# WKV time mixing, then shared and top-two routed expert layers

A Trainium2 kernel in raw Bass, and a series of changes to it. Each change is traced through the code, then its result is given.

Sixteen tiles of 128 tokens pass through `turns`, which every engine stream walks in the same order. From turn `LAG` on, the shared expert of an earlier tile `j` runs beside the time mixing of tile `i`. `load_x1` brings residual rows into one half of `sb1`, `accumulate` adds the gated shared-expert sum on `dve`, and `store_acc` writes the rows out. After thirteen such tiles, 39 slots of gathered rows are computed, and stored by `store_y` through the same two halves, and the last combines add them to the output. Engines and DMAs are ordered against one another by semaphores that count upward: 1 for each compute step and 16 for each DMA.

## The inputs

The reference program's inputs, by name, type and shape:

~~~text
x: float32 [16, 128, 512]
ctx_2048: float32 [16, 128, 512]
L0_xattn_w: float32 [512]
L0_xattn_u: float32 [512]
L0_ffn_gate_w: float32 [8, 512]
L0_ffn_expert_gate_w: float32 [8, 256, 512]
L0_ffn_expert_up_w: float32 [8, 256, 512]
L0_ffn_expert_down_w: float32 [8, 512, 256]
L0_ffn_shared_gate_w: float32 [1024, 512]
L0_ffn_shared_up_w: float32 [1024, 512]
L0_ffn_shared_down_w: float32 [512, 1024]
L0_ffn_shared_expert_gate_w: float32 [1, 512]
~~~

## The kernel

This version passes the check below. Parts that the changes do not touch are left out, as marked.

~~~python
from contextlib import ExitStack
import concourse.bass as bass
from concourse import mybir
F32, F16, I32, U32 = mybir.dt.float32, mybir.dt.float16, mybir.dt.int32, mybir.dt.uint32
ALU, ACT, AX = mybir.AluOpType, mybir.ActivationFunctionType, mybir.AxisListType
ds = bass.ds
P = 128
B, T, H = 16, 128, 512
E, IE, IS, TOPK = 8, 256, 1024, 2
HC = H // P
IC = IE // P
SU = IS // IE
NSLOT = (TOPK * B * T + E * (P - 1)) // P
GUW, DW = HC * 2 * IE, IC * H
UW = GUW + DW
LAG = 5
NX = LAG + 1
SH1 = 13
SPLIT0 = 3
XS = 1024.0
EPS = 1e-5
RN = E + 1
SHARED, ROUTER = E, E + 1
S_GU, S_D, TANH, KAPPA, YINV = range(5)
HI_LO = [(0, 0), (0, 1), (1, 0)]
WKV0 = E * UW
SH0 = WKV0 + 4 * 2 * H
N_EXP = SU * SH1
N_TAIL = N_EXP + NSLOT
COMB1, COMB2 = 6, 12
TOP_STEPS, GATE_STEPS, NORM_STEPS, SCALE_STEPS = 5, 1, 4, 10
CONSTS, WKVC = 12, 6
RT_EXP, RT_MASK = 2, 5
def wait_from(eng, sem, value):
    if not (isinstance(value, int) and value <= 0):
        eng.wait_ge(sem, value)
def span(ap, start, n):
    return ap[:, start:start + n] if isinstance(start, int) else ap[:, ds(start, n)]
def rows(dram, t):
    return dram[t * P:(t + 1) * P, :] if isinstance(t, int) else dram[ds(t * P, P), :]
def turns(eng, turn):
    turn(0)
    with eng.Fori(1, SPLIT0) as i:
        turn(i)
    turn(SPLIT0, shared_split=0)
    turn(SPLIT0 + 1, shared_split=2)
    turn(LAG, j=0, e=0)
    with eng.Fori(LAG + 1, LAG + E - 1) as i:
        turn(i, j=i - LAG, e=i - LAG)
    with eng.Fori(LAG + E - 1, B - 1) as i:
        turn(i, j=i - LAG)
    turn(B - 1, j=B - 1 - LAG)
class Link:
    def __init__(self, eng, sem):
        self.eng, self.sem, self.n = eng, sem, 0
    def __call__(self, ins):
        self.n += 1
        ins.then_inc(self.sem, 1)
        self.eng.wait_ge(self.sem, self.n)
def build(nc, x, ctx_t, wu, wr, wgu, wd, out):
    ctx = ExitStack()
    with ctx:
        def sb(name, shape, dt=F32):
            return ctx.enter_context(nc.sbuf_tensor(name, shape, dt))
        def bank(name):
            return ctx.enter_context(nc.psum_tensor(name, [P, 512], F32))
        def sems(names):
            return [ctx.enter_context(nc.semaphore(n)) for n in names.split()]
        x1_dram = nc.dram_tensor("x1_rows", (B * T, H), F32).ap()
        xn_dram = nc.dram_tensor("xn_rows", (B * T, H), F32).ap()
        acc_dram = nc.dram_tensor("acc_rows", (B * T, H), F32).ap()
        y_dram = nc.dram_tensor("expert_rows", (NSLOT * P, H), F32).ap()
        ids_dram = nc.dram_tensor("slot_tokens", (NSLOT * P, 1), I32).ap()
        wall = sb("wall", [P, SH0 + SU * UW])
        wall16 = wall[:, :].bitcast(F16)
        xt = sb("xt", [P, NX * 2 * H], F16)
        xb, cb = sb("xb", [P, 2 * H]), sb("cb", [P, 2 * H])
        kb, yb, xnb = sb("kb", [P, H]), sb("yb", [P, H]), sb("xnb", [P, H])
        growth, decay = sb("growth", [P, HC * T]), sb("decay", [P, HC * T])
        th = [sb(f"th{i}", [P, IE]) for i in range(2)]
        hb = [sb(f"hb{i}", [P, IE]) for i in range(2)]
        hx = [sb(f"hx{i}", [P, 2 * IE], F16) for i in range(2)]
        sb1 = sb("sb1", [P, 2 * H])
        ident, ones, tri = sb("ident", [P, P]), sb("ones", [P, P]), sb("tri", [P, P])
        wkvc, wu_sb = sb("wkvc", [P, 8, HC]), sb("wu_sb", [P, 2 * HC])
        wr_raw, wr_hl = sb("wr_raw", [P, HC * RN]), sb("wr_hl", [P, 2, HC * RN], F16)
        st6, mv, nrm = sb("st6", [P, 2, 6]), sb("mv", [P, 2, 2]), sb("nrm", [P, 2, 4])
        mhalf, warm = sb("mhalf", [P, 1]), sb("warm", [P, 1])
        ssq, scw, scf, sci = sb("ssq", [P, 2 * SU]), sb("scw", [P, 2]), sb("scf", [P, 9]), sb("sci", [P, 9], I32)
        scl = sb("scl", [P, (E + 2) * 5])
        lgt, mx8, ix8 = sb("lgt", [P, RN]), sb("mx8", [P, 8]), sb("ix8", [P, 8], U32)
        sg = sb("sg", [P, 1])
        lga, mxa, ixa = sb("lga", [P, B * E]), sb("mxa", [P, B * TOPK]), sb("ixa", [P, B * TOPK])
        gate, w12 = sb("gate", [P, B]), sb("w12", [P, TOPK, B])
        posi, toki = sb("posi", [P, TOPK, B], I32), sb("toki", [P, B], I32)
        eidi, idsi = sb("eidi", [P, NSLOT], I32), sb("idsi", [P, NSLOT], I32)
        idx = [sb(f"idx{i}", [P, 1], I32) for i in range(2)]
        iota8, iotaj, restart = sb("iota8", [P, E]), sb("iotaj", [P, NSLOT]), sb("restart", [P, E * B])
        gy = sb("gy", [P, 2])
        def taken(n, at=[0]):
            at[0] += n
            return cb[:, at[0] - n:at[0]]
        r_d, r_m, r_one0, r_one1, r_mask = taken(B * E), taken(B * TOPK), taken(B * E), taken(B * E), taken(B * E)
        r_tot, r_incl, r_pos, r_prod = growth[:, 0:128], growth[:, 128:256], growth[:, 256:384], growth[:, 384:512]
        r_sum, r_inv, r_posf = taken(B), taken(B), taken(TOPK * B)
        r_cnt, r_tiles, r_end, r_off = taken(E).bitcast(I32), taken(E), taken(E), taken(E)
        r_cmp, r_eid = taken(NSLOT * E), taken(NSLOT)
        ids_back, ids_float = yb[0:NSLOT, 0:P].bitcast(I32), yb[0:NSLOT, P:2 * P]
        xg = [xb[:, 0:H], xb[:, H:2 * H]]
        xe = [kb[:, :].bitcast(F16), xnb[:, :].bitcast(F16)]
        KT, YT, XT, LG = bank("KT"), bank("YT"), bank("XT"), bank("LG")
        GU = [bank("GU0"), bank("GU1")]
        HT, DN = bank("HT"), bank("DN")
        small_ld, x_ld, e_ld, s1_ld = sems("small_ld x_ld e_ld s1_ld")
        sh_ld = sems("sh_ld0 sh_ld1 sh_ld2 sh_ld3")
        x1_st, xn_st, acc_st, y_st, out_st = sems("x1_st xn_st acc_st y_st out_st")
        consts, tables, tables_act = sems("consts tables tables_act")
        stat1, agg1, norm1, k_rdy, k_t, kp1, kp2, exps, v1, v2 = sems(
            "stat1 agg1 norm1 k_rdy k_t kp1 kp2 exps v1 v2")
        scans, nd, rcp, ymul, y_rdy, y_t, x1_rdy, stat2, agg2, norm2 = sems(
            "scans nd rcp ymul y_rdy y_t x1_rdy stat2 agg2 norm2")
        xn_rdy, xn_t, x_hi, x_lo, logits, lg_rdy, gate_tanh, top, gated = sems(
            "xn_rdy xn_t x_hi x_lo logits lg_rdy gate_tanh top gated")
        gu, tanh, a1, h_rdy, h_t, h_hi, h_lo, dn, dn_free = sems("gu tanh a1 h_rdy h_t h_hi h_lo dn dn_free")
        sq, sq_sum, sq_red, scale_step, w_hi, w_ws, w_lo = sems("sq sq_sum sq_red scale_step w_hi w_ws w_lo")
        rt, rt_exp, rt_sums, rt_pos, ids_zero, ids_zst, scattered, ids_ld, ids_f, ids_t, ids_rdy = sems(
            "rt rt_exp rt_sums rt_pos ids_zero ids_zst scattered ids_ld ids_f ids_t ids_rdy")
        gather = sems("gather0 gather1")
        idx_rdy, g_t, g_hi, g_lo, y_rdy_e = sems("idx_rdy g_t g_hi g_lo y_rdy_e")
        cgather, acc_ld = sems("cgather0 cgather1"), sems("acc_ld0 acc_ld1")
        comb1, comb2, wr_lo, gyr, waited = sems("comb1 comb2 wr_lo gyr waited")
        def wkv(t, r, n=1):
            if isinstance(t, int):
                return wall[:, WKV0 + ((t % 2) * 4 + r) * H:WKV0 + ((t % 2) * 4 + r + n) * H]
            return wall[:, ds((t % 2) * (4 * H) + (WKV0 + r * H), n * H)]
        def combine_row(t, r):
            a = WKV0 + ((t % 2) * 4 + r) * H
            return wall[:, a:a + H]
        def part(buf, t):
            return buf[:, (t % 2) * H:(t % 2 + 1) * H] if isinstance(t, int) else buf[:, ds((t % 2) * H, H)]
        def xt_row(t, lo):
            return span(xt, (t % NX) * (2 * H) + lo * H, H)
        def split(base, off, n):
            return wall16[:, 2 * base + off:2 * base + off + n] if isinstance(base, int) \
                else wall16[:, ds(base * 2 + off, n)]
        def gate_up(base, lo, c, n=1):
            return split(base, lo * GUW + c * 2 * IE, n * 2 * IE)
        def down(base, lo, c, n=1):
            return split(base, 2 * GUW + lo * DW + c * H, n * H)
        def scale(row, k):
            return span(scl, row * 5 + k, 1)
        def sh_base(s):
            return SH0 + s * UW
        def unit_no(j):
            return SU * j if not isinstance(j, int) or j < SH1 else N_TAIL + SU * (j - SH1)
        def sum_no(j):
            return j if not isinstance(j, int) or j < SH1 else j + NSLOT
        def plain(eng):
            eng.sem_inc(waited, 1)
        block = ctx.enter_context(nc.Block())
        @block.sync
        def _(sp):
            def load(t):
                wait_from(sp, y_rdy, t - 1)
                plain(sp)
                wait_from(sp, x_ld, t * 32)
                plain(sp)
                wait_from(sp, x1_st, (t - 1) * 16)
                plain(sp)
                sp.dma_start(part(xb, t), rows(x, t)).then_inc(x_ld, 16)
                sp.dma_start(part(cb, t), rows(ctx_t, t)).then_inc(x_ld, 16)
            def store_x1(t):
                sp.wait_ge(x1_rdy, t + 1)
                plain(sp)
                sp.dma_start(rows(x1_dram, t), part(xb, t)).then_inc(x1_st, 16)
            def store_xn(t):
                sp.wait_ge(xn_rdy, t + 1)
                plain(sp)
                sp.dma_start(rows(xn_dram, t), xnb[:]).then_inc(xn_st, 16)
            def load_x1(j):
                wait_from(sp, s1_ld, j * 16)
                plain(sp)
                sp.wait_ge(x1_st, (j + 1) * 16)
                plain(sp)
                wait_from(sp, acc_st, (j - 1) * 16)
                plain(sp)
                sp.dma_start(part(sb1, j), rows(x1_dram, j)).then_inc(s1_ld, 16)
            def store_acc(j):
                sp.wait_ge(dn_free, sum_no(j) + 1)
                plain(sp)
                sp.dma_start(rows(acc_dram, j), part(sb1, j)).then_inc(acc_st, 16)
            def load_expert(e):
                base = (e + 1) * UW
                wait_from(sp, e_ld, e * 32)
                plain(sp)
                sp.wait_ge(w_lo, SU + e)
                plain(sp)
                src = (wgu[e], wd[e]) if isinstance(e, int) else tuple(
                    w[ds(e, 1), :, :].rearrange("a p n -> (a p) n") for w in (wgu, wd))
                sp.dma_start(span(wall, base, GUW), src[0]).then_inc(e_ld, 16)
                sp.dma_start(span(wall, base + GUW, DW), src[1]).then_inc(e_ld, 16)
            sp.dma_start(wu_sb[:], wu).then_inc(small_ld, 16)
            sp.dma_start(wr_raw[:], wr).then_inc(small_ld, 16)
# ... lines 204 to 210 left out
            sp.dma_start(ids_dram.rearrange("(j p) a -> j (p a)", p=P),
                         yb[0:NSLOT, 0:P].bitcast(I32)).then_inc(ids_zst, 16)
            def turn(i, j=None, e=None, shared_split=None):
                if e is not None:
                    load_expert(e)
                if j is not None:
                    if not (isinstance(j, int) and j == 0):
                        store_acc(j - 1)
                    load_x1(j)
                if not (isinstance(i, int) and i == 0):
                    store_x1(i - 1)
                    store_xn(i - 1)
                    if not (isinstance(i, int) and i == B - 1):
                        load(i + 1)
            turns(sp, turn)
            store_acc(B - LAG - 1)
            store_x1(B - 1)
            store_xn(B - 1)
            load_x1(B - LAG)
            sp.wait_ge(y_rdy, B)
            load_expert(E - 1)
            for j in range(B - LAG, SH1):
                if j > B - LAG:
                    load_x1(j)
                if j < SH1 - 1:
                    store_acc(j)
            sp.wait_ge(scattered, TOPK * B * 16)
            sp.wait_ge(rt_pos, 1)
            sp.dma_start(ids_back, ids_dram.rearrange("(j p) a -> j (p a)", p=P)).then_inc(ids_ld, 16)
            store_acc(SH1 - 1)
            def store_y(j):
                sp.wait_ge(y_st, j * 16)
                plain(sp)
                sp.wait_ge(dn_free, j + (SH1 + 1))
                plain(sp)
                sp.dma_start(rows(y_dram, j), part(sb1, j)).then_inc(y_st, 16)
            with sp.Fori(0, NSLOT) as j:
                store_y(j)
            def load_acc(t):
                wait_from(sp, comb2, t - 1)
                sp.wait_ge(acc_st, 16 * (t + 1))
                sp.dma_start(combine_row(t, 0), rows(acc_dram, t)).then_inc(acc_ld[t % 2], 16)
            def store_out(t):
                sp.wait_ge(comb2, t + 1)
                sp.dma_start(rows(out, t), combine_row(t, 0)).then_inc(out_st, 16)
                if t + 2 < B:
                    sp.wait_ge(out_st, 16 * (t + 1))
                    load_acc(t + 2)
            sp.wait_ge(y_st, NSLOT * 16)
            load_x1(SH1)
            load_x1(SH1 + 1)
            sp.wait_ge(w_lo, SU + E)
            load_acc(0)
            load_acc(1)
            store_acc(SH1)
            load_x1(SH1 + 2)
            for t in range(COMB1):
# ... lines 268 to 276 left out
        def _(pool):
# ... lines 278 to 295 left out
            def norm(t, k, stats_rdy, steps, used):
                pool.wait_ge(stats_rdy, t + 1)
                wait_from(pool, used, t)
                plain(pool)
                nc.gpsimd.tensor_scalar(nrm[:, k, 0:1], mv[:, k, 1:2], EPS, None, ALU.add).then_inc(steps, 1)
                nc.gpsimd.tensor_scalar(nrm[:, k, 1:2], mv[:, k, 0:1], -1.0, None, ALU.mult).then_inc(steps, 1)
                pool.wait_ge(steps, t * NORM_STEPS + 2)
                nc.gpsimd.tensor_tensor(nrm[:, k, 2:3], nrm[:, k, 0:1], mhalf[:], ALU.pow).then_inc(steps, 1)
                pool.wait_ge(steps, t * NORM_STEPS + 3)
                nc.gpsimd.tensor_tensor(nrm[:, k, 3:4], nrm[:, k, 1:2], nrm[:, k, 2:3], ALU.mult).then_inc(steps, 1)
            def second_exponent(t):
                pool.wait_ge(kp1, t + 1)
                nc.gpsimd.tensor_tensor(wkv(t, 2).rearrange("p (c t) -> p c t", c=HC),
                                        wkv(t, 0).rearrange("p (c t) -> p c t", c=HC),
                                        wkvc[:, 4, :].unsqueeze(2).to_broadcast([P, HC, T]), ALU.add).then_inc(kp2, 1)
            def second_product(t):
                pool.wait_ge(exps, t + 1)
                nc.gpsimd.tensor_tensor(wkv(t, 3), wkv(t, 2), part(cb, t), ALU.mult).then_inc(v2, 1)
# ... lines 314 to 323 left out
            pool.wait_ge(tables, WKVC)
            def turn(i, j=None, e=None, shared_split=None):
                second_exponent(i)
                if not (isinstance(i, int) and i == 0):
                    norm(i - 1, 1, agg2, norm2, xn_rdy)
                second_product(i)
                if not (isinstance(i, int) and i == B - 1):
                    norm(i + 1, 0, agg1, norm1, k_rdy)
                if e is not None:
                    expert_lo(e)
# ... lines 334 to 344 left out
            def gather_tile(j, r):
                wait_from(pool, gather[r], (j - 2) // 2 * 16 + 16 if isinstance(j, int) else 16 * ((j - r) // 2))
                pool.tensor_copy(idx[r][:], span(idsi, j, 1)).then_inc(idx_rdy, 1)
                wait_from(pool, g_t, j - 1)
# ... lines 349 to 359 left out
            pool.wait_ge(w_lo, SU + E)
            pool.wait_ge(y_st, NSLOT * 16)
            for t in range(B):
                wait_from(pool, comb2, t - 1)
# ... lines 364 to 370 left out
        def _(act):
            def square(src, junk, n, out1):
                nc.scalar.activation(junk, src, ACT.Square, accum_out=out1).then_inc(sq, 1)
            act.wait_ge(consts, CONSTS)
            nc.scalar.activation(warm[:], mhalf[:], ACT.Tanh).then_inc(tables_act, 1)
            act.wait_ge(tables, WKVC)
            nc.scalar.activation(wkvc[:, 6, :], wkvc[:, 5, :], ACT.Exp).then_inc(tables_act, 1)
            act.wait_ge(small_ld, 32)
            square(wr_raw[:], growth[:, 0:HC * RN], HC * RN, ssq[:, 0:1])
            def first_norm(t):
                act.wait_ge(norm1, (t + 1) * NORM_STEPS)
                wait_from(act, k_t, t)
                plain(act)
                nc.scalar.activation(kb[:], part(xb, t), ACT.Identity, bias=nrm[:, 0, 3:4],
                                     scale=nrm[:, 0, 2:3]).then_inc(k_rdy, 1)
            def second_norm(t):
                act.wait_ge(norm2, (t + 1) * NORM_STEPS)
                wait_from(act, xn_t, t)
                wait_from(act, xn_st, 16 * t)
                plain(act)
                nc.scalar.activation(xnb[:], part(xb, t), ACT.Identity, bias=nrm[:, 1, 3:4],
                                     scale=nrm[:, 1, 2:3]).then_inc(xn_rdy, 1)
            def both_exps(t):
                act.wait_ge(kp2, t + 1)
                rows2 = wkv(t, 0, 4).rearrange("p (a n) -> p a n", a=2)[:, :, 0:H]
                plain(act)
                nc.scalar.activation(rows2, rows2, ACT.Exp).then_inc(exps, 1)
            def act_hi(t):
                act.wait_ge(xn_t, t + 1)
                plain(act)
                nc.scalar.activation(xt_row(t, 0), XT[:], ACT.Copy, scale=XS).then_inc(x_hi, 1)
            def router_out(t):
                act.wait_ge(logits, t + 1)
                wait_from(act, top, t * TOP_STEPS)
                nc.scalar.activation(lgt[:], LG[:, 0:RN], ACT.Copy, scale=scale(ROUTER, YINV)).then_inc(lg_rdy, 1)
                act.wait_ge(lg_rdy, t + 1)
                wait_from(act, gated, t * GATE_STEPS)
                nc.scalar.activation(sg[:], lgt[:, E:E + 1], ACT.Tanh, scale=0.5).then_inc(gate_tanh, 1)
            def unit_tanh(n, par, row):
                act.wait_ge(gu, n + 1)
                wait_from(act, h_rdy, n - 1)
                plain(act)
                nc.scalar.activation(th[par][:], GU[par][:, 0:IE], ACT.Tanh, scale=scale(row, TANH)).then_inc(tanh, 1)
            def unit_hi(n, par):
                act.wait_ge(h_t, n + 1)
                wait_from(act, dn, n - 1)
                nc.scalar.activation(hx[par][:, 0:IE], HT[:, 0:IE], ACT.Copy).then_inc(h_hi, 1)
            def shared_square(s):
                act.wait_ge(sh_ld[s], 32)
                wait_from(act, sq_sum, 1)
                raw = (4 + s) * UW
                square(span(wall, raw, GUW), span(wall, s * UW, GUW), GUW, ssq[:, s:s + 1])
                square(span(wall, raw + GUW, DW), span(wall, s * UW + GUW, DW), DW, ssq[:, SU + s:SU + s + 1])
            def shared_hi(s):
                raw = (4 + s) * UW
                act.wait_ge(scale_step, 2 * SCALE_STEPS + 1)
                nc.scalar.activation(gate_up(sh_base(s), 0, 0, HC), span(wall, raw, GUW), ACT.Copy,
                                     scale=scale(SHARED, S_GU)).then_inc(w_hi, 1)
                nc.scalar.activation(down(sh_base(s), 0, 0, IC), span(wall, raw + GUW, DW), ACT.Copy,
                                     scale=scale(SHARED, S_D)).then_inc(w_hi, 1)
            def expert_square(e, k):
                raw = (e + 1) * UW
# ... lines 433 to 440 left out
            def expert_hi(e):
                raw = (e + 1) * UW
                act.wait_ge(scale_step, (e + 3) * SCALE_STEPS + 1)
                plain(act)
                nc.scalar.activation(gate_up(e * UW, 0, 0, HC), span(wall, raw, GUW), ACT.Copy,
                                     scale=scale(e, S_GU)).then_inc(w_hi, 1)
                nc.scalar.activation(down(e * UW, 0, 0, IC), span(wall, raw + GUW, DW), ACT.Copy,
                                     scale=scale(e, S_D)).then_inc(w_hi, 1)
                act.wait_ge(w_hi, 2 * SU + 3 + 2 * e)
                plain(act)
                nc.scalar.activation(span(wall, raw, GUW), span(wall, raw, GUW), ACT.Copy,
                                     scale=scale(e, S_GU)).then_inc(w_ws, 1)
                nc.scalar.activation(span(wall, raw + GUW, DW), span(wall, raw + GUW, DW), ACT.Copy,
                                     scale=scale(e, S_D)).then_inc(w_ws, 1)
            first_norm(0)
            act.wait_ge(scale_step, SCALE_STEPS + 1)
            nc.scalar.activation(wr_hl[:, 0, :], wr_raw[:], ACT.Copy, scale=scale(ROUTER, S_GU)).then_inc(w_hi, 1)
            def turn(i, j=None, e=None, shared_split=None):
                is_first, is_last = isinstance(i, int) and i == 0, isinstance(i, int) and i == B - 1
                n = None if j is None else j * SU
                if n is not None and not (isinstance(j, int) and j == 0):
                    unit_hi(n - 1, 1)
                both_exps(i)
                if n is not None:
                    unit_tanh(n, 0, SHARED)
                if not is_first:
                    second_norm(i - 1)
                if n is not None:
                    unit_hi(n, 0)
                    if e is not None:
                        expert_square(e, 0)
                    unit_tanh(n + 1, 1, SHARED)
                if not is_first:
                    act_hi(i - 1)
                if n is not None:
                    unit_hi(n + 1, 1)
                    if e is not None:
                        expert_square(e, 1)
                    unit_tanh(n + 2, 0, SHARED)
                    unit_hi(n + 2, 0)
                if not is_last:
                    first_norm(i + 1)
                if not is_first:
                    router_out(i - 1)
                if n is not None:
                    unit_tanh(n + 3, 1, SHARED)
                if e is not None:
                    expert_hi(e)
                if is_first:
                    shared_square(0)
                    shared_square(1)
                if shared_split is not None:
                    if shared_split == 0:
                        shared_square(2)
                        shared_square(3)
                    shared_hi(shared_split)
                    shared_hi(shared_split + 1)
# ... lines 498 to 518 left out
            def route_exps():
                act.wait_ge(rt, RT_EXP)
                nc.scalar.activation(r_d, r_d, ACT.Exp).then_inc(rt_exp, 1)
                nc.scalar.activation(r_m, r_m, ACT.Exp).then_inc(rt_exp, 1)
            route_exps()
            for j in range(B - LAG + 1, SH1):
                shared_tile(j)
            def gathered_hi(j, r):
                act.wait_ge(g_t, j + 1)
                wait_from(act, gu, N_EXP + j - 1)
                nc.scalar.activation(xe[r][:, 0:H], XT[:], ACT.Copy, scale=XS).then_inc(g_hi, 1)
            def expert_unit(j, r, ahead=True):
                e = act.value_load(span(eidi[0:1, :], j, 1), min_val=0, max_val=E - 1)
                unit_hi(N_EXP + j - 1, (N_EXP + 1 + r) % 2)
                if ahead:
                    gathered_hi(j + 1, 1 - r)
                unit_tanh(N_EXP + j, (N_EXP + r) % 2, e)
# ... lines 536 to 547 left out
        def _(pe):
            def transposes(dst, src, n, done):
                for c in range(n):
                    ins = nc.tensor.transpose(dst[:, c * P:(c + 1) * P], src[:, c * P:(c + 1) * P], ident[:])
                ins.then_inc(done, 1)
            def keys_t(t):
                pe.wait_ge(k_rdy, t + 1)
                wait_from(pe, kp1, t)
                transposes(KT, kb, HC, k_t)
            def y_back(t):
                pe.wait_ge(y_rdy, t + 1)
                wait_from(pe, x1_rdy, t)
                transposes(YT, yb, HC, y_t)
            def xn_t_(t):
                pe.wait_ge(xn_rdy, t + 1)
                wait_from(pe, x_lo, t)
                transposes(XT, xnb, HC, xn_t)
            def router(t):
                pe.wait_ge(x_lo, t + 1)
                if isinstance(t, int) and t == 0:
                    pe.wait_ge(wr_lo, 1)
                wait_from(pe, lg_rdy, t)
                for m in range(3 * HC):
                    c, (xp, wp) = m // 3, HI_LO[m % 3]
                    ins = nc.tensor.matmul(LG[:, 0:RN], span(xt, (t % NX) * (2 * H) + (xp * H + c * P), P),
                                           wr_hl[:, wp, c * RN:(c + 1) * RN], start=m == 0, stop=m == 3 * HC - 1)
                ins.then_inc(logits, 1)
            def sum_squares(k, squares, cols):
                pe.wait_ge(sq, squares)
                nc.tensor.matmul(YT[:, 0:cols], ones[:], ssq[:, 0:cols], start=True, stop=True).then_inc(sq_sum, 1)
# ... lines 578 to 583 left out
            def hidden_t(n, par):
                pe.wait_ge(h_rdy, n + 1)
                wait_from(pe, h_lo, n)
                transposes(HT, hb[par], IC, h_t)
            def down_products(n, par, base, start, stop, sums):
                pe.wait_ge(h_lo, n + 1)
                if start:
                    wait_from(pe, dn_free, sums)
                for m in range(3 * IC):
                    c, (hp, wp) = m // 3, HI_LO[m % 3]
# ... lines 594 to 604 left out
            def shared_down(j, u):
                return sh_base(u), u == 0, u == SU - 1, sum_no(j)
            def shared_lhs(j):
                return lambda xp, c: span(xt, (j % NX) * (2 * H) + (xp * H + c * P), P)
# ... lines 609 to 619 left out
            keys_t(0)
            def turn(i, j=None, e=None, shared_split=None):
                is_first, is_last = isinstance(i, int) and i == 0, isinstance(i, int) and i == B - 1
                def sums():
                    if e is not None:
                        sum_squares(2 + e, 2 * SU + 3 + 2 * e, 2)
                    if shared_split == 0:
                        sum_squares(1, 2 * SU + 1, 2 * SU)
                def y_turn():
                    if e is not None:
                        pe.wait_ge(sq_red, e + 3)
                    if shared_split == 0:
                        pe.wait_ge(sq_red, 2)
                    if is_first:
                        pe.wait_ge(sq_red, 1)
                    y_back(i)
                if j is None:
                    if not is_first:
                        xn_t_(i - 1)
                        router(i - 1)
                    sums()
                    y_turn()
                    keys_t(i + 1)
                else:
                    prev = None if isinstance(j, int) and j == 0 else shared_down(j - 1, SU - 1)
                    def second_half(u):
                        if u == 1:
                            xn_t_(i - 1)
                        if u == 2:
                            router(i - 1)
                            sums()
                    shared_units(j, prev, second_half)
                    if not is_last:
                        keys_t(i + 1)
                    y_turn()
            turns(pe, turn)
            def last_of_mix(u):
                if u == 1:
                    xn_t_(B - 1)
                if u == 2:
                    router(B - 1)
                    sum_squares(1 + E, 2 * SU + 1 + 2 * E, 2)
# ... lines 662 to 668 left out
            def ids_back_t():
                pe.wait_ge(ids_f, 1)
                nc.tensor.transpose(KT[:, 0:NSLOT], ids_float, ident[0:NSLOT, 0:NSLOT]).then_inc(ids_t, 1)
# ... lines 672 to 677 left out
            def gathered_t(j, r):
                pe.wait_ge(gather[r], 16 * (j // 2 + 1) if isinstance(j, int) else 16 * ((j - r) // 2 + 1))
                wait_from(pe, g_lo, j)
                transposes(XT, xg[r], HC, g_t)
# ... lines 682 to 711 left out
        def _(dve):
            TT, STT = nc.vector.tensor_tensor, nc.vector.scalar_tensor_tensor
            def grid(ap):
                return ap.rearrange("p (c t) -> p c t", t=T)
            def keys(t):
                dve.wait_ge(k_t, t + 1)
                wait_from(dve, ymul, t - 1)
                TT(wkv(t, 0), KT[:], growth[:], ALU.subtract).then_inc(kp1, 1)
            def scans_(t):
# ... lines 721 to 724 left out
                for r in range(2):
                    nc.vector.tensor_tensor_scan(wkv(t, r), decay[:], wkv(t, r), 0.0, ALU.mult,
                                                 ALU.add).then_inc(scans, 1)
                dve.wait_ge(scans, t * 2 + 2)
                dve.wait_ge(v2, t + 1)
                now, before = grid(wkv(t, 2, 2))[:, :, 1:T], grid(wkv(t, 0, 2))[:, :, 0:T - 1]
                TT(now, now, before, ALU.add).then_inc(nd, 1)
            def reciprocals(t, first):
                if first == 0:
                    dve.wait_ge(nd, t + 1)
                for c in range(first, first + 2):
                    a = wkv_chunk(t, 2, c)
                    nc.vector.reciprocal(a, a).then_inc(rcp, 1)
            def wkv_chunk(t, r, c):
                off = r * H + c * T
                if isinstance(t, int):
                    return wall[:, WKV0 + (t % 2) * 4 * H + off:WKV0 + (t % 2) * 4 * H + off + T]
                return wall[:, ds((t % 2) * (4 * H) + (WKV0 + off), T)]
# ... lines 743 to 751 left out
            def stats(t, k, stat, agg, used):
                plain(dve)
                nc.vector.bn_stats(st6[:, k, :], part(xb, t)).then_inc(stat, 1)
                dve.wait_ge(stat, t + 1)
                wait_from(dve, used, t * NORM_STEPS)
                plain(dve)
                nc.vector.bn_aggr(mv[:, k, :], st6[:, k, :]).then_inc(agg, 1)
            def stats1(t):
                dve.wait_ge(x_ld, t * 32 + 32)
                stats(t, 0, stat1, agg1, norm1)
            def residual(t):
                dve.wait_ge(y_t, t + 1)
                TT(part(xb, t), YT[:], part(xb, t), ALU.add).then_inc(x1_rdy, 1)
                dve.wait_ge(x1_rdy, t + 1)
                stats(t, 1, stat2, agg2, norm2)
            def act_lo(t):
                dve.wait_ge(x_hi, t + 1)
                STT(xt_row(t, 1), XT[:], XS, xt_row(t, 0), ALU.mult, ALU.subtract).then_inc(x_lo, 1)
            def top2_gate(t):
                dve.wait_ge(lg_rdy, t + 1)
                plain(dve)
                nc.vector.max(mx8[:], lgt[:, 0:E]).then_inc(top, 1)
                dve.wait_ge(top, t * TOP_STEPS + 1)
                plain(dve)
                nc.vector.max_index(ix8[:], mx8[:], lgt[:, 0:E]).then_inc(top, 1)
                dve.wait_ge(gate_tanh, t + 1)
                nc.vector.tensor_scalar(span(gate, t, 1), sg[:], 0.5, 0.5, ALU.mult, ALU.add).then_inc(gated, 1)
                nc.vector.tensor_scalar(span(lga, t * E, E), lgt[:, 0:E], 1.0, None, ALU.mult).then_inc(top, 1)
                nc.vector.tensor_scalar(span(mxa, t * TOPK, TOPK), mx8[:, 0:TOPK], 1.0, None,
                                        ALU.mult).then_inc(top, 1)
                dve.wait_ge(top, t * TOP_STEPS + 2)
                nc.vector.tensor_scalar(span(ixa, t * TOPK, TOPK), ix8[:, 0:TOPK], 1.0, None,
                                        ALU.mult).then_inc(top, 1)
            def scales(k, row):
                base = 0 if isinstance(k, int) and k == 0 else k * SCALE_STEPS + 1
                n = 0
                def step(ins):
                    nonlocal n
                    n += 1
                    ins.then_inc(scale_step, 1)
                    dve.wait_ge(scale_step, base + n)
                dve.wait_ge(sq_sum, k + 1)
                if isinstance(row, int) and row == SHARED:
                    ins = nc.vector.tensor_reduce(scw[:], YT[:, 0:2 * SU].rearrange("p (a s) -> p a s", s=SU),
                                                  AX.X, ALU.max)
                else:
                    ins = nc.vector.tensor_copy(scw[:], YT[:, 0:2])
                ins.then_inc(sq_red, 1)
                dve.wait_ge(sq_red, k + 1)
                e2, h2, e_gu, h_gu, h_d = sci[:, 0:2], sci[:, 2:4], sci[:, 0:1], sci[:, 2:3], sci[:, 3:4]
                field = [sci[:, 4 + f:5 + f] for f in range(5)]
                TS = nc.vector.tensor_scalar
                step(TS(e2, scw[:].bitcast(I32), 23, None, ALU.logical_shift_right))
                step(TS(h2, e2, 1, None, ALU.add))
                step(TS(h2, h2, 1, None, ALU.logical_shift_right))
                step(TS(sci[:, 4:6], h2, -1, 205, ALU.mult, ALU.add))
                step(TS(field[TANH], h_gu, 38, None, ALU.add))
                step(STT(field[KAPPA], h_gu, 2, e_gu, ALU.mult, ALU.subtract))
                step(TS(field[KAPPA], field[KAPPA], 83, None, ALU.add))
                step(STT(field[YINV], e_gu, -84, h_d, ALU.add, ALU.add))
                step(TS(field[YINV], field[YINV], 0, 254, ALU.max, ALU.min))
                step(TS(span(scl, row * 5, 5).bitcast(I32), sci[:, 4:9], 23, None, ALU.logical_shift_left))
                assert n == SCALE_STEPS
# ... lines 815 to 821 left out
            def hidden(n, par, row):
                dve.wait_ge(tanh, n + 1)
                STT(th[par][:], th[par][:], 1.0, GU[par][:, 0:IE], ALU.add, ALU.mult).then_inc(a1, 1)
                dve.wait_ge(a1, n + 1)
                wait_from(dve, h_t, n - 1)
                STT(hb[par][:], th[par][:], scale(row, KAPPA), GU[par][:, IE:2 * IE], ALU.mult,
                    ALU.mult).then_inc(h_rdy, 1)
            def hidden_lo(n, par):
                dve.wait_ge(h_hi, n + 1)
                TT(hx[par][:, IE:2 * IE], HT[:, 0:IE], hx[par][:, 0:IE], ALU.subtract).then_inc(h_lo, 1)
            def accumulate(j):
                dve.wait_ge(gated, j * GATE_STEPS + GATE_STEPS)
                TT(gy[:, 0:1], span(gate, j, 1), scale(SHARED, YINV), ALU.mult).then_inc(gyr, 1)
                dve.wait_ge(dn, unit_no(j) + SU)
                dve.wait_ge(s1_ld, j * 16 + 16)
                dve.wait_ge(gyr, j + 1)
                STT(part(sb1, j), DN[:], gy[:, 0:1], part(sb1, j), ALU.mult, ALU.add).then_inc(dn_free, 1)
            dve.wait_ge(consts, CONSTS)
            stats1(0)
# ... lines 841 to 863 left out
            STT(wr_hl[:, 1, :], wr_raw[:], scale(ROUTER, S_GU), wr_hl[:, 0, :], ALU.mult,
                ALU.subtract).then_inc(wr_lo, 1)
            def turn(i, j=None, e=None, shared_split=None):
                is_first, is_last = isinstance(i, int) and i == 0, isinstance(i, int) and i == B - 1
                n = None if j is None else j * SU
                later = n is not None and not (isinstance(j, int) and j == 0)
                keys(i)
                if later:
                    hidden_lo(n - 1, 1)
                if not is_first:
                    residual(i - 1)
                if n is not None:
                    hidden(n, 0, SHARED)
                if later:
                    accumulate(j - 1)
                scans_(i)
                if n is not None:
                    hidden_lo(n, 0)
                    hidden(n + 1, 1, SHARED)
                if not is_first:
                    act_lo(i - 1)
                reciprocals(i, 0)
                if n is not None:
                    hidden_lo(n + 1, 1)
                reciprocals(i, 2)
                if n is not None:
                    hidden(n + 2, 0, SHARED)
                quotient(i)
                if n is not None:
                    hidden_lo(n + 2, 0)
                if not is_last:
                    stats1(i + 1)
                if not is_first:
                    top2_gate(i - 1)
                if e is not None:
                    scales(e + 2, e)
                if shared_split is not None:
                    if shared_split == 0:
                        scales(1, SHARED)
                    shared_lo(shared_split)
                    shared_lo(shared_split + 1)
                if n is not None:
                    hidden(n + 3, 1, SHARED)
# ... lines 907 to 928 left out
            def te(ap):
                return ap.rearrange("p (t e) -> p t e", t=B)
            def et(ap):
                return ap.rearrange("p (e t) -> p e t", e=E)
            def choice(k, buf):
                return buf[:, :].rearrange("p (t k) -> p t k", k=TOPK)[:, :, k:k + 1]
            def route_choices():
                dve.wait_ge(top, TOP_STEPS * B)
                step(TT(te(r_d), te(lga[:]), choice(0, mxa).to_broadcast([P, B, E]), ALU.subtract))
                step(TT(r_m.rearrange("p (t k) -> p t k", k=TOPK), mxa[:, :].rearrange("p (t k) -> p t k", k=TOPK),
# ... lines 939 to 983 left out
            def gathered_lo(j, r):
                dve.wait_ge(g_hi, j + 1)
                STT(xe[r][:, H:2 * H], XT[:], XS, xe[r][:, 0:H], ALU.mult, ALU.subtract).then_inc(g_lo, 1)
            def expert_rows(j, r, e):
                dve.wait_ge(dn, N_EXP + j + 1)
                if isinstance(j, int) and j < 2:
                    dve.wait_ge(acc_st, 16 * SH1)
                else:
                    dve.wait_ge(y_st, j * 16 - 16)
                nc.vector.tensor_scalar(sb1[:, r * H:(r + 1) * H], DN[:], scale(e, YINV), None,
                                        ALU.mult).then_inc(dn_free, 1)
            def expert_unit(j, r, before, ahead=True):
                e = dve.value_load(span(eidi[0:1, :], j, 1), min_val=0, max_val=E - 1)
# ... lines 997 to 1016 left out
            def combine(t):
                dve.wait_ge(acc_ld[t % 2], 16 * (t // 2 + 1))
                dve.wait_ge(cgather[t % 2], 32 * (t // 2 + 1))
                for k, done in enumerate((comb1, comb2)):
                    STT(combine_row(t, 0), combine_row(t, 1 + k), w12[:, k, t:t + 1], combine_row(t, 0),
                        ALU.mult, ALU.add).then_inc(done, 1)
                    if k == 0:
                        dve.wait_ge(comb1, t + 1)
            def combines(first, last):
                def beside(u):
                    for t in range(first, last):
                        if (t - first) * SU // (last - first) == u:
                            combine(t)
# ... lines 1030 to 1038 left out
def kernel(**inputs):
    import numpy as np
    from concourse import bacc
    from concourse.bass_utils import run_bass_kernel_spmd
    def halves(gate, up):
        both = np.stack([gate.reshape(-1, IE, HC, P), up.reshape(-1, IE, HC, P)], axis=1)
        return both.transpose(0, 4, 3, 1, 2).reshape(-1, P, GUW)
    def downs(w):
        return w.reshape(-1, H, IC, P).transpose(0, 3, 2, 1).reshape(-1, P, DW)
# ... lines 1048 to 1062 left out
    aps = {n: nc.dram_tensor(n, v.shape, F32, kind="ExternalInput").ap() for n, v in arrays.items()}
    out = nc.dram_tensor("out", (B * T, H), F32, kind="ExternalOutput").ap()
# ... lines 1065 to 1068 left out
~~~

## The check

Each version is built for the chip and then run in the instruction-level simulator with its race detector on. The run must end, and the outputs must be finite and agree with the reference within bounds. A version can fail by a data race (a PSUM bank conflict among them), a semaphore race, a deadlock, NaN or inf, wrong values, a read of memory that it has not written, or a refusal by the build. The simulator fills memory that was never written with NaN and refuses most reads of bytes that still belong to an earlier tile.

## Change 1, to the kernel above

~~~diff
--- before.py
+++ after.py
@@ -232,8 +232,7 @@
             for j in range(B - LAG, SH1):
                 if j > B - LAG:
                     load_x1(j)
-                if j < SH1 - 1:
-                    store_acc(j)
+                store_acc(j)
             sp.wait_ge(scattered, TOPK * B * 16)
             sp.wait_ge(rt_pos, 1)
             sp.dma_start(ids_back, ids_dram.rearrange("(j p) a -> j (p a)", p=P)).then_inc(ids_ld, 16)
~~~

The change drops the `if j < SH1 - 1` guard, so the `sp` loop over `range(B - LAG, SH1)` calls `store_acc(j)` for every `j`. Two things are to be checked: whether the wait of `expert_rows` for `acc_st` at `16 * SH1` covers every `store_acc` read of `sb1`, and whether `dn_free` can reach the count for tile `SH1 - 1` before `ids_back` is loaded.

`store_acc` adds 16 to `acc_st`. The turns store tiles 0 to 9, `store_acc(B - LAG - 1)` tile 10, and the edited loop, with `j` = 11 and 12, tiles 11 and 12. The printed `store_acc(SH1 - 1)` still follows, so tile 12 is stored twice. `expert_rows` waits for 16 * 13 = 208, which thirteen stores supply, so the fourteenth reads half 0 of `sb1` uncovered. That hazard lies further along `sp` than the next place.

Tile 12's first store waits for `dn_free` at 13 and now precedes the `ids_back` load. The thirteenth increment is `accumulate(12)`, which waits for `dn` at 52, hence unit 51. `down_products` needs `h_lo` at 52, `hidden_lo` needs `h_hi` at 52, and `act` calls `unit_hi` for unit 51 in `expert_unit` of slot 0. That body already runs `gathered_hi` for slot 1, so slot 0's stands earlier, waiting for `g_t` at 1. `gathered_t` needs rows gathered through `idsi`, the slot ids that `ids_back` delivers. `ids_ld` stays 0 while `sp` holds at `dn_free` 12, so the circle closes in a deadlock.

Verdict: it deadlocks.

Result: the version deadlocked.

~~~text
DeadlockException: Deadlock detected!
simulate(): machine quiescent with 9 timeline(s) still parked — deadlock:
  Core 0: DVE waits for SP, SP waits for DVE.
  The program has branches, so an instruction said to be still to come may never run.
  Core 0: DVE is stuck at I-5789 (TensorCopy, kernel.py:980): ids_ld (Sem168) is 0 and must be >= 16. SP I-484 (DMACopy, kernel.py:238) would add 16, but comes 3 instructions after I-480, where SP is stuck.
  Core 0: SP is stuck at I-480 (EventSemaphore, just before kernel.py:191): dn_free (Sem153) is 12 and must be >= 13. DVE I-5826 (TensorScalarPtr, kernel.py:837) would add 1, but comes 15 instructions after I-5789, where DVE is stuck; 10 more instructions would add to it.
[cut]
~~~

## Change 2, to the kernel above

~~~diff
--- before.py
+++ after.py
@@ -39,8 +39,7 @@
 def rows(dram, t):
     return dram[t * P:(t + 1) * P, :] if isinstance(t, int) else dram[ds(t * P, P), :]
 def turns(eng, turn):
-    turn(0)
-    with eng.Fori(1, SPLIT0) as i:
+    for i in range(SPLIT0):
         turn(i)
     turn(SPLIT0, shared_split=0)
     turn(SPLIT0 + 1, shared_split=2)
@@ -231,15 +230,14 @@
             load_expert(E - 1)
             for j in range(B - LAG, SH1):
                 if j > B - LAG:
+                    store_acc(j - 1)
                     load_x1(j)
-                if j < SH1 - 1:
-                    store_acc(j)
             sp.wait_ge(scattered, TOPK * B * 16)
             sp.wait_ge(rt_pos, 1)
             sp.dma_start(ids_back, ids_dram.rearrange("(j p) a -> j (p a)", p=P)).then_inc(ids_ld, 16)
             store_acc(SH1 - 1)
             def store_y(j):
-                sp.wait_ge(y_st, j * 16)
+                wait_from(sp, y_st, j * 16)
                 plain(sp)
                 sp.wait_ge(dn_free, j + (SH1 + 1))
                 plain(sp)
~~~

The change unrolls the opening turns into a Python loop, moves `store_acc` ahead of `load_x1` in the tail loop, and uses `wait_from` in `store_y`. Two things are to be checked: whether integer turn numbers give the same slices and necessary waits as the `Fori` register did, and whether the tail loop issues each `store_acc` and `load_x1` once in an order whose waits can be met.

`turns` calls `turn` for 0, 1 and 2 in either form; only the type of `i` differs for 1 and 2. `part` yields offset `(t % 2) * H`, `rows` yields `t * P`, and `wkv` yields `WKV0 + ((t % 2) * 4 + r) * H` in both branches. `is_first` and `is_last` are false for 1 and 2 in both forms. `wait_from` drops only waits for 0 or less, such as `top` at 0 in `router_out(0)`, which always hold. Positive ones remain: `load(2)` asks for `y_rdy` 1, `x_ld` 64 and `x1_st` 16. `router(0)` gains a wait for `wr_lo` at 1, which `dve` increments before its turns begin.

The tail loop has `j` = 11 and 12. The earlier code issued `store_acc(11)` in the first trip and `load_x1(12)` in the second; the edited loop issues both, in that order, in the second. `load_x1(12)` needs `acc_st` at 176, eleven stores, and twelve are issued. `store_acc(12)` stays behind the `ids_back` load. In `store_y`, `j` is a register, so `wait_from` emits the same wait.

Verdict: it passes the check.

Result: the version passed the check.

## Change 3, on top of change 2

~~~diff
--- before.py
+++ after.py
@@ -181,7 +181,7 @@
                 plain(sp)
                 sp.wait_ge(x1_st, (j + 1) * 16)
                 plain(sp)
-                wait_from(sp, acc_st, (j - 1) * 16)
+                wait_from(sp, acc_st, j * 16 if not isinstance(j, int) or j < SH1 else (j - 1) * 16)
                 plain(sp)
                 sp.dma_start(part(sb1, j), rows(x1_dram, j)).then_inc(s1_ld, 16)
             def store_acc(j):
@@ -242,7 +242,8 @@
                 sp.wait_ge(dn_free, j + (SH1 + 1))
                 plain(sp)
                 sp.dma_start(rows(y_dram, j), part(sb1, j)).then_inc(y_st, 16)
-            with sp.Fori(0, NSLOT) as j:
+            store_y(0)
+            with sp.Fori(1, NSLOT) as j:
                 store_y(j)
             def load_acc(t):
                 wait_from(sp, comb2, t - 1)
~~~

The change makes `load_x1` wait for `acc_st` at `j * 16` for register `j` and integers below `SH1`, and peels `store_y(0)` from its loop. Two things are to be checked: whether `store_acc(j - 1)` is issued on `sp` before every `load_x1(j)` that waits for it, and whether the peeled call and `Fori(1, NSLOT)` store every slot once with matching `dn_free` and `y_st` counts.

`load_x1(0)` asks for 0, which `wait_from` skips. In the turns with `j` = 1 to 10, `store_acc(j - 1)` stands directly before `load_x1(j)`, so `j` stores are issued when `j * 16` is awaited. `store_acc(10)` precedes `load_x1(11)`, which asks for 176, and the tail loop puts `store_acc(11)` before `load_x1(12)`, which asks for 192. Every awaited store has already passed its own `dn_free` wait on `sp`, so only DMA completion is outstanding and no circle can form. Tiles 13, 14 and 15 keep 192, 208 and 224, against 13, 13 and 14 stores issued.

`store_y(0)` skips its `y_st` wait for 0 and asks for `dn_free` at 14: thirteen calls of `accumulate` and the first `expert_rows`. Its integer slices name rows 0 to 127 and columns 0 to 511 of `sb1`. `Fori(1, NSLOT)` covers slots 1 to 38, each waiting for `y_st` at `j * 16`, which all `j` earlier stores supply, and for `dn_free` at `j` + 14. Thirty-nine stores add 624, exactly the later `NSLOT * 16`.

Verdict: it passes the check.

Result: the version passed the check.
